# A change to a kernel

A Trainium2 kernel in raw Bass. Each change is traced through the code before it is run; then its result is given, and at the end why.

## The inputs

From the reference program:

~~~python
kernel_name = 'mk_adaln_d2_jaxref_r8_11a483'
~~~

The reference program's inputs, by name, type and shape:

~~~text
L0_attn_inputs: float32 [8, 1024, 128]
L0_attn_Wq: float32 [128, 32]
L0_attn_Wk: float32 [128, 32]
L0_attn_Wvdown: float32 [128, 32]
L0_attn_Wvup: float32 [32, 128]
L0_ffn_Wg: float32 [128, 128]
L0_ffn_bg: float32 [128]
L0_ffn_We: float32 [8, 128, 128]
L0_ffn_be: float32 [8, 128]
L0_c: float32 [8, 128]
L0_wmod: float32 [128, 768]
L1_attn_Wq: float32 [128, 128]
L1_attn_Wk: float32 [128, 128]
L1_attn_Wv: float32 [128, 128]
L1_attn_Wout: float32 [128, 128]
L1_attn_bout: float32 [128]
L1_ffn_W1: float32 [8, 512, 128]
L1_ffn_b1: float32 [8, 512]
L1_ffn_W2: float32 [8, 128, 512]
L1_ffn_b2: float32 [8, 128]
L1_c: float32 [8, 128]
L1_wmod: float32 [128, 768]
~~~

## The kernel

This version passes the check below. Parts that the changes do not touch are left out, as marked.

~~~python
import numpy as np
import concourse.bass as bass
import concourse.mybir as mybir
F32 = mybir.dt.float32
BF16 = mybir.dt.bfloat16
U32 = mybir.dt.uint32
ALU = mybir.AluOpType
ACT = mybir.ActivationFunctionType
AX = mybir.AxisListType
P = 128
B, N, C = 8, 1024, 128
T = N // P
D0 = 32
EXPERTS = 8
# ... lines 15 to 20 left out
NEG = float(np.finfo(np.float32).min)
PARTS = 3
Q_PART = (0, 0, 0, 1, 1, 2)
K_PART = (0, 1, 2, 0, 1, 0)
PRODUCTS = len(Q_PART)
K_MAX = PRODUCTS * 8
K_EXP = K_MAX + PARTS
ROW_HALF = 64
GROUP = 2
# ... lines 30 to 36 stand in the diff
BUFFERS = 3
def chunks(i):
    return [(c, min(BANK, (i + 1) * P - c)) for c in range(0, (i + 1) * P, BANK)]
# ... lines 40 to 47 stand in the diff
            out += ([("times_v_a", n - 3)] if n - 3 >= SPLIT_FROM else []) + [("times_v", n - 3)]
        if 2 <= n < T + 2:
            out += [("transpose_p", n - 2, c) for c in range(len(blocks(n - 2)))]
        if 1 <= n < T + 1:
# ... lines 52 to 59 stand in the diff
            out += [("hm", t + 1)]
# ... lines 61 to 73 stand in the diff
              "w2T": "act", "wff": "dve", "wout_mm": "dve", "channels_b": "act", "ffn": "dve", "nm": "act"}
SPLIT_FROM = 4
FRONT_FROM, FRONT_HALVES = -2 * (T + LEAD), 2 * PERIOD - 2
WEIGHTS_FROM, BACK_FROM = 90, 4
WORK = {"gates": 5, "channels": 6, "qk0": 10, "v0": 11, "scores": 4, "transpose_p": 6, "wg": 11, "onehotT": 8, "moe_a": 11,
        "moe": 10, "qk1": 11, "v1": 11, "nm": 1, "w2T": 6, "wff_a": 10, "wff": 12, "wout_mm": 11, "channels_b": 6, "ffn": 11}
ROOM, ROOM_MOST = (11, 1), 16
def work(stage):
    if stage[0] == "times_v_a":
        return 3 * ((stage[2] + 1) // 2)
    if stage[0] == "times_v":
        return 3 * (stage[2] + 2 - ((stage[2] + 1) // 2 if stage[2] >= SPLIT_FROM else 0))
    return WORK.get(stage[0], 0)
def make_plan():
    first = [(s[0], 0, *s[1:]) for s in front_stages() if s]
    last = [(s[0], B - 1, *s[1:]) for s in BACK if s]
    wanted = []
# ... lines 91 to 97 stand in the diff
            stages = front_stages()
            want(("front", b), stages, b, start, (end - start) / len(stages))
        want(("weights", b), BACK_WEIGHTS, b, 2 * b * PERIOD + WEIGHTS_FROM, 3)
        if b < B - 1:
            want(("back", b), BACK, b, 2 * (b + 1) * PERIOD + BACK_FROM, 2)
    plan, reached, free, room, room_at, held = {}, {}, -4 * PERIOD, 0, -4 * PERIOD, None
    waiting = sorted(wanted, key=lambda w: w[0])
    for h in range(-2 * LEAD, 2 * PAIRS * T + 2):
        room, filled, blocked, left = min(room + ROOM[h % 2], ROOM_MOST), False, set(), []
        for want_ in waiting:
            at, line, stage = want_
            fills = stage[0] in EMPTIED_BY or stage[0].endswith("_a")
            if at > h or line in blocked or fills and (filled or held not in (None, line) or room * 2 < work(stage)):
                blocked.add(line)
                left.append(want_)
                continue
            plan.setdefault(h, []).append(stage)
            if fills:
                filled, held, room = True, line if stage[0].endswith("_a") else None, room - work(stage)
        waiting = left
    assert not waiting
    return first, plan, last
class Side:
    def __init__(self, bank, filled, by, emptied, before):
        self.bank, self.filled, self.by, self.emptied, self.before = bank, filled, by, emptied, before
def side_table(first, plan, last):
    table, held, counts, filled = {}, {}, {"act": 0, "dve": 0}, 0
    steps = [s for at in sorted(plan) for s in plan[at]]
    for stages, banks in ((first, 2 * BUFFERS + 1), (steps, 1), (last, 2 * BUFFERS + 1)):
        n = 0
        for stage in stages:
            by = EMPTIED_BY.get(stage[0])
# ... lines 130 to 149 left out
    def wait_ge(self, sem, value):
        if value > self.waited.get(sem.name, 0):
            self.waited[sem.name] = value
            self.e.wait_ge(sem, value)
# ... lines 154 to 166 left out
def build(nc, ctx, x_in, Wq0, Wk0, Wvdown, Wvup, Wg, bg, We, be, c0, wmod0,
          Wq1, Wk1, Wv1, Wout, bout, W1, b1, W2, b2, c1, wmod1, consts, select, out):
    S = {name: ctx.enter_context(nc.semaphore(name)) for name in SEMAPHORES}
    first, plan, last = make_plan()
    side, before_steps = side_table(first, plan, last)
    unit_order, unit_at = unit_table()
    def sb(name, shape, dt=F32):
        return ctx.enter_context(nc.sbuf_tensor(name, shape, dt))
# ... lines 175 to 179 left out
    ident, tril, iota8 = const_sb[:, 0:P], const_sb[:, P:2 * P], const_sb[:, 2 * P:]
    ident_bf = sb("ident_bf", [P, P], BF16)
# ... lines 182 to 185 left out
    wg, we = sb("wg", [C, C]), sb("we", [C, EXPERTS, C])
# ... lines 187 to 192 left out
    gate_sb = sb("gate_sb", [B, 4, C])
    gates = [sb(f"gates{i}", [P, 4, C]) for i in range(3)]
    xs = [sb(f"x{i}", [P, T, C]) for i in range(4)]
    xn_f, hT_f = sb("xn_f", [P, T, C]), sb("hT_f", [C, N])
    st_f, mv_f, sm_f = sb("st_f", [P, T, 6]), sb("mv_f", [P, T, 2]), sb("sm_f", [P, 3, T])
    wv0b = sb("wv0b", [C, C])
    qk1_parts = [sb("q1_parts", [P, PARTS, N], BF16), sb("k1_parts", [P, PARTS, N], BF16)]
    qk0_parts = qk1_parts[0][0:2 * D0, :, :]
    rest = sb("rest", [P, N])
# ... lines 202 to 206 left out
    nm0, rs0 = sb("nm0", [P, T]), sb("rs0", [P, T])
# ... lines 208 to 211 left out
    onehot = sb("onehot", [P, T, PARTS, EXPERTS], BF16)
    onehotT = sb("onehotT", [PARTS * EXPERTS, N], BF16)
    masks = sb("masks", [C, EXPERTS, N], BF16)
    hm = [sb(f"hm{i}", [C, EXPERTS, P]) for i in range(2)]
    q_ops = sb("q_ops", [P, SLOTS, GROUP, N], BF16)
    k_ops = sb("k_ops", [P, SLOTS, GROUP, N], BF16)
# ... lines 218 to 225 stand in the diff
    sums = sb("sums", [HEADS * T, P])
    over_sums = sb("over_sums", [HEADS * DH, N])
    xn_b = sb("xn_b", [P, T, C])
    hT_b = sb("hT_b", [C, N])
    st_b, mv_b, sm_b = sb("st_b", [P, T, 6]), sb("mv_b", [P, T, 2]), sb("sm_b", [P, 3, T])
# ... lines 231 to 234 left out
    gate_s = w2_sb[0:B, :].rearrange("p (j c) -> p j c", c=C)
    c_sb, c_e = (hT_b[0:B, i * 2 * C:(i + 1) * 2 * C].rearrange("p (l c) -> p l c", c=C) for i in range(2))
    wvd, wvu, wvdT = hT_b[:, 512:512 + D0], hT_b[0:D0, 640:640 + C], hT_b[0:D0, 768:768 + C]
    be_f, be_r = o_sb[0:EXPERTS, 0:C], o_sb[0:EXPERTS, C:2 * C]
    be_parts = o_sb[0:EXPERTS, 2 * C:2 * C + PARTS * C // 2].bitcast(BF16).rearrange("p (r c) -> p r c", c=C)
    wff = sb("wff", [C, 2, C])
    woutb, boutb = sb("woutb", [C, C]), sb("boutb", [P, C])
    products_dram = nc.dram_tensor("products", [2, 2, HEADS, PRODUCTS, DH, N], BF16, kind="Internal").ap()
    masks_dram = nc.dram_tensor("masks_rows", [EXPERTS, N], BF16, kind="Internal").ap()
    attention_dram = nc.dram_tensor("attention", [2, HEADS, VW, N], F32, kind="Internal").ap()
# ... lines 245 to 250 stand in the diff
        return S[f"in_x{b % 4}"], 16 * (b // 4 + 1)
# ... lines 252 to 258 stand in the diff
        at = unit_at[kind, n]
        before = unit_order[at - BUFFERS] if at >= BUFFERS else None
        return buffers[at % BUFFERS], before
    def rows_of(hh, count):
        return slice(ROW_HALF * hh, ROW_HALF * hh + count)
    def tensor_program():
        e, pe = nc.tensor, Engine(nc.tensor, S["pe_own"])
        def empty(key):
            u = side[key]
            if u.before:
                pe.wait_ge(S["side_" + u.before.by], u.before.emptied)
            return psum[u.bank]
        def emptied(*key):
            u = side[key]
            pe.wait_ge(S["side_" + u.by], u.emptied)
# ... lines 274 to 279 left out
        for j in range(2):
            m = e.transpose(psum[0][:, j * B:(j + 1) * B], c_e[:, j, :], ident[0:B, 0:B])
# ... lines 282 to 301 left out
        e.transpose(psum[6][:, 0:B * KC], b1_nat[:, :], ident[0:B * KC, 0:B * KC]).then_inc(S["b1_transposed"], 1)
# ... lines 303 to 313 left out
        def channels(b, which, half):
            v = empty(("channels", b, which, half))
            pe.wait_ge(S["xn"], norm(b, which, half))
            transposes(v, xn_f, half)
        def qk0(b, half):
# ... lines 319 to 321 left out
            e.matmul(v[0:2 * D0, :], wqk0[:, :], hT_f[:, halves(half)[1]], start=True, stop=True).then_inc(S["side_filled"], 1)
# ... lines 323 to 360 left out
        def onehotT_stage(b):
            ohT = empty(("onehotT", b)).bitcast(BF16)
            pe.wait_ge(S["onehot"], b + 1)
            pe.wait_ge(S["ident_bf"], 1)
            for t in range(T):
                m = e.transpose(ohT[0:PARTS * EXPERTS, t * P:(t + 1) * P], onehot[:, t, :, :].rearrange("p r e -> p (r e)"), ident_bf[:, :])
            m.then_inc(S["side_filled"], 1)
        def moe_a(b, t):
            o = empty(("moe", b, t))[:, 0:C]
            emptied("onehotT", b)
            pe.wait_ge(S["be3_in"], PARTS * 16)
            e.matmul(o, onehotT[:, t * P:(t + 1) * P], be3[:, :], start=True, stop=False)
# ... lines 373 to 380 left out
        def qk1(b, w, half):
            v = empty(("qk1", b, w, half))
            emptied("channels", b, 2, half)
            e.matmul(v, wT1[:, w, :], hT_f[:, halves(half)[1]], start=True, stop=True).then_inc(S["side_filled"], 1)
        def v1_stage(b, half):
            v = empty(("v1", b, half))
            emptied("channels", b, 2, half)
            four(v, lambda j: hT_f[:, (4 * half + j) * P:(4 * half + j + 1) * P], wT1[:, 2, :])
        def nm_stage(pair):
# ... lines 390 to 396 stand in the diff
            for j in range(KC):
                m = e.transpose(v[:, j * P:(j + 1) * P], w2_sb[:, j * P:(j + 1) * P], ident)
            m.then_inc(S["side_filled"], 1)
        def wff_a(b):
            v = empty(("wff", b))[:, 0:C]
            emptied("w2T", b)
            for j in range(KC):
                e.matmul(v, w1_sb[:, j, :], w2T[:, j, :], start=j == 0, stop=j == KC - 1)
        def wff_stage(b):
            v = psum[side["wff", b].bank][:, 0:2 * C]
# ... lines 407 to 409 left out
        def wout_mm(b, half):
            v = empty(("wout_mm", b, half))
# ... lines 412 to 418 left out
        def ffn(b, half):
            v = empty(("ffn", b, half))
            emptied("channels_b", b, half)
            emptied("wff", b)
            four(v, lambda j: hT_b[:, (4 * half + j) * P:(4 * half + j + 1) * P], wff[:, 0, :])
        stages = {"gates": gates_stage, "channels": channels, "qk0": qk0, "v0": v0_stage, "scores": scores, "transpose_p": transpose_p,
                  "times_v_a": times_v_a, "times_v": times_v, "wg": wg_stage, "onehotT": onehotT_stage, "moe_a": moe_a, "moe": moe,
                  "qk1": qk1, "v1": v1_stage, "nm": nm_stage, "w2T": w2T_stage, "wff_a": wff_a, "wff": wff_stage, "wout_mm": wout_mm, "channels_b": channels_b, "ffn": ffn}
# ... lines 427 to 431 left out
        def max_scores(n):
            pair, i, half = n // (2 * T), n // 2 % T, n % 2
            slot, of = pair // GROUP % SLOTS, pair % GROUP
            buffer = buffer_of("max", n)
            pe.wait_ge(*operands(pair // GROUP))
# ... lines 437 to 440 left out
        def exp_scores(n):
            pair, kb, half = n // (2 * T), n // 2 % T, n % 2
            slot, of = pair // GROUP % SLOTS, pair % GROUP
# ... lines 444 to 467 left out
        for bank, u in before_steps.items():
            if bank:
                pe.wait_ge(S["side_" + u.by], u.emptied)
# ... lines 471 to 483 left out
    def scalar_program():
        e, act = nc.scalar, Engine(nc.scalar, S["act_own"])
        def filled(*key):
            act.wait_ge(S["side_filled"], side[key].filled)
# ... lines 488 to 493 left out
        e.copy(cT[:, :, :], psum[0][:, 0:2 * B].rearrange("p (l b) -> p l b", b=B)).then_inc(S["cT"], 1)
# ... lines 495 to 504 left out
        e.copy(b1T[:, :], psum[6][:, 0:B * KC]).then_inc(S["b1T"], 1)
        def gates_stage(b):
            v = filled("gates", b)
            if b >= 3:
                act.wait_ge(S["side_dve"], side["wff", b - 3].emptied)
                act.wait_ge(S["x2"], 2 * (b - 3) + 2)
            e.copy(gates[b % 3][:, :, :].rearrange("p j c -> p (j c)"), v).then_inc(S["side_act"], 1)
        def channels(b, which, half):
# ... lines 513 to 523 left out
        def qk0(b, half):
            v, cols = filled("qk0", b, half), halves(half)[1]
            act.wait_ge(S["parts0"], 16 * PRODUCTS * b)
            e.copy(qk0_parts[:, 0, cols], v[0:2 * D0, :])
            act.wait_ge(S["split"], 3 * b)
            e.copy(rest[0:2 * D0, cols], v[0:2 * D0, :]).then_inc(S["side_act"], 1)
        def v0_stage(b, half):
# ... lines 531 to 533 left out
            e.copy(v0[:, halves(half)[0], 0:C], four(v)).then_inc(S["side_act"], 1)
# ... lines 535 to 541 left out
        def softmax(b, i):
            s, n = s0[i % 2], (i + 1) * P
            start = P if i == T - 1 else 0
            act.wait_ge(S["nm0"], b * T + i + 1)
            e.activation(s[:, start:P + n], s[:, start:P + n], ACT.Exp, bias=nm0[:, i:i + 1]).then_inc(S["p0"], 1)
        def transpose_p(b, i, c):
            v, some = filled("transpose_p", b, i, c), blocks(i)[c]
            before = (b, i - 2) if i >= 2 else (b - 1, i + T - 2)
# ... lines 550 to 561 stand in the diff
                act.wait_ge(S["side_filled"], side["moe", b - 1, T - 1].filled)
                act.wait_ge(S["masks_out"], 16 * b)
            e.copy(onehotT[:, :], v.bitcast(BF16)[0:PARTS * EXPERTS, :]).then_inc(S["side_act"], 1)
        def moe(b, t):
            v = filled("moe", b, t)
            act.wait_ge(S["gp"], b + 1)
            act.wait_ge(S["gexp"], b + 1)
            e.activation(xn_f[:, t, :], v[:, 0:C], ACT.Relu, scale=gp[:, t:t + 1]).then_inc(S["side_act"], 1)
        def qk1(b, w, half):
            v, cols = filled("qk1", b, w, half), halves(half)[1]
# ... lines 572 to 577 left out
            if w:
                act.wait_ge(S["side_filled"], side["channels", b, 2, 1].filled)
                r = xn_f[:, :, :].rearrange("p t c -> p (t c)")
            else:
                act.wait_ge(S["nm0"], (b + 1) * T)
                r = rest
            e.copy(r[:, cols], v).then_inc(S["side_act"], 1)
        def v1_stage(b, half):
            v = filled("v1", b, half)
            act.wait_ge(S["pv_done"], (b - 1) * PERIOD)
            e.copy(v1[b % 2][:, halves(half)[0], :, 0:DH], v.rearrange("p (t h d) -> p t h d", t=4, d=DH)).then_inc(S["side_act"], 1)
        def nm_stage(pair):
# ... lines 590 to 592 left out
            e.copy(nm_rows[pair % 2][:, :], v).then_inc(S["side_act"], 1)
        def w2T_stage(b):
            v = filled("w2T", b)
            if b:
                act.wait_ge(S["side_filled"], side["wff", b - 1].filled)
            e.copy(w2T[:, :, :].rearrange("p k c -> p (k c)"), v).then_inc(S["side_act"], 1)
        def channels_b(b, half):
# ... lines 600 to 603 left out
            e.activation(hT_b[:, halves(half)[1]], v, ACT.Identity, scale=modT[:, 1, 3, b:b + 1], bias=modT[:, 1, 2, b:b + 1]).then_inc(S["side_act"], 1)
        stages = {"gates": gates_stage, "channels": channels, "qk0": qk0, "v0": v0_stage, "scores": scores, "softmax": softmax,
                  "transpose_p": transpose_p, "gating": gating, "onehotT": onehotT_stage, "moe": moe, "qk1": qk1, "v1": v1_stage,
                  "nm": nm_stage, "w2T": w2T_stage, "channels_b": channels_b}
# ... lines 608 to 612 left out
        def copy_values(pair):
            act.wait_ge(S["pv_done"], T * (pair + 1))
            act.wait_ge(S["attention_out"], 64 * pair)
            act.wait_ge(S["be3_in"], PARTS * 16)
# ... lines 617 to 620 left out
        for h in range(-2 * LEAD, PAIRS * UNITS + 2):
            if 0 <= h < PAIRS * UNITS:
                exps(h)
            if h > 1 and h % UNITS == 1:
                copy_values(h // UNITS - 1)
# ... lines 626 to 631 left out
    def vector_program():
        e, dve = nc.vector, Engine(nc.vector, S["dve_own"])
        def after(instruction):
            dve.wait_ge(dve.own, dve.tally(instruction))
        def filled(*key):
            dve.wait_ge(S["side_filled"], side[key].filled)
            return psum[side[key].bank]
        def four(v):
# ... lines 640 to 667 stand in the diff
            for half in range(HALVES):
                if which == 1:
                    dve.wait_ge(S["side_filled"], side["channels", b, 0, half].filled)
# ... lines 671 to 678 stand in the diff
        e.tensor_tensor(c_e[:, :, :], c_e[:, :, :], c_sb[:, :, :], op=ALU.mult).then_inc(S["c_silu"], 1)
        apply(0, 0)
        e.tensor_copy(ident_bf[:, :], ident).then_inc(S["ident_bf"], 1)
        dve.wait_ge(S["mod_mm"], 1)
        mod_view = psum[1][:, 0:2 * 4 * B].rearrange("p (l j b) -> p l j b", l=2, j=4)
        e.tensor_copy(modT[:, :, 0::2, :], mod_view[:, :, 0::2, :])
        e.tensor_scalar(modT[:, :, 1::2, :], mod_view[:, :, 1::2, :], 1.0, None, ALU.add).then_inc(S["mod"], 1)
        dve.wait_ge(S["gate_mm"], 1)
        gate_view = psum[2][0:B, :].rearrange("p (j c) -> p j c", c=C)
        flat, sign2 = gate_sb[:, :, :].rearrange("p j c -> p (j c)"), gate_s.rearrange("p j c -> p (j c)")
        e.tensor_scalar(gate_s, gate_view, 0.0, 2.0, ALU.is_ge, ALU.mult)
        after(e.tensor_copy(gate_sb[:, :, :], gate_view))
        after(e.scalar_tensor_tensor(flat, sign2, -1.0, flat, ALU.add, ALU.mult))
        after(e.tensor_scalar(flat, flat, 0.25, None, ALU.max))
        e.scalar_tensor_tensor(flat, sign2, -1.0, flat, ALU.add, ALU.mult).then_inc(S["gate"], 1)
# ... lines 694 to 697 left out
        after(e.tensor_copy(be_parts[:, 0, :], be_f[:, :]))
        after(e.tensor_tensor(be_r[:, :], be_f[:, :], be_parts[:, 0, :], op=ALU.subtract))
        after(e.tensor_copy(be_parts[:, 1, :], be_r[:, :]))
        e.tensor_tensor(be_parts[:, 2, :], be_r[:, :], be_parts[:, 1, :], op=ALU.subtract).then_inc(S["be_split"], 1)
        def split(parts, r, rows_):
            after(e.tensor_tensor(r[0:rows_, :], r[0:rows_, :], parts[0:rows_, 0, :], op=ALU.subtract))
            after(e.tensor_scalar(parts[0:rows_, 1, :], r[0:rows_, :], 1.0, 0.0, ALU.mult, ALU.add))
            e.tensor_tensor(parts[0:rows_, 2, :], r[0:rows_, :], parts[0:rows_, 1, :], op=ALU.subtract).then_inc(S["split"], 1)
        def ops0(b):
            if b:
                return
            dve.wait_ge(S["side_act"], side["qk0", b, 1].emptied)
            split(qk0_parts, rest, 2 * D0)
        def parts(b, w):
            if b:
                return
            dve.wait_ge(S["side_act"], side["qk1", b, w, 1].emptied)
            split(qk1_parts[w], xn_f[:, :, :].rearrange("p t c -> p (t c)") if w else rest, P)
# ... lines 716 to 723 stand in the diff
        def times_v(b, i):
            o, x = filled("times_v", b, i), xs[b % 4]
            after(e.reciprocal(rs0[:, i:i + 1], o[:, C:C + 1]))
            e.scalar_tensor_tensor(x[:, i, :], o[:, 0:C], rs0[:, i:i + 1], x[:, i, :], ALU.mult, ALU.add).then_inc(S["side_dve"], 1)
        def wg_stage(b, half):
# ... lines 729 to 745 stand in the diff
                dve.wait_ge(S["side_filled"], side["moe", b - 1, T - 1].filled)
            e.tensor_tensor(onehot[:, :, :, :], iota8.unsqueeze(1).unsqueeze(1).broadcast_to([P, T, PARTS, EXPERTS]),
                            eidx_f[:, :].unsqueeze(2).unsqueeze(3).broadcast_to([P, T, PARTS, EXPERTS]), op=ALU.is_equal).then_inc(S["onehot"], 1)
        def over_gating(b):
            dve.wait_ge(S["gexp"], b + 1)
            e.reciprocal(gp[:, :], gsum[:, :]).then_inc(S["gp"], 1)
# ... lines 752 to 758 stand in the diff
            if b:
                dve.wait_ge(S["side_filled"], side["ffn", b - 1, 1].filled)
                dve.wait_ge(S["x_wff"], b)
            e.tensor_tensor(wff[:, :, :], v[:, 0:2 * C].rearrange("p (j c) -> p j c", c=C),
                            gates[b % 3][:, 3, :].unsqueeze(1).broadcast_to([P, 2, C]), op=ALU.mult).then_inc(S["side_dve"], 1)
# ... lines 764 to 766 left out
        def numerators(b, half):
            if b < B - 1:
# ... lines 769 to 771 left out
            cols = halves(half)[1]
            e.tensor_tensor(numer[:, cols], numer[:, cols], over_sums[:, cols], op=ALU.mult).then_inc(S["numer"], 1)
        def wout_mm(b, half):
# ... lines 775 to 783 stand in the diff
            for half in range(HALVES):
                dve.wait_ge(S["side_filled"], side["channels_b", b - 1, half].filled)
                norm_apply(xs[b % 4], xn_b, sm_b, half, (S["small_b"], 2 * b + half + 1), S["xn_b"])
        def ffn(b, half):
            v, x, tiles = filled("ffn", b, half), xs[b % 4], halves(half)[0]
# ... lines 789 to 795 stand in the diff
            dve.wait_ge(S["max_filled"], n + 1)
# ... lines 797 to 803 stand in the diff
                row_max(h + 2 * LEAD)
            for name, *at in plan.get(h, ()):
# ... lines 806 to 810 left out
    def gpsimd_program():
        e, pool = nc.gpsimd, Engine(nc.gpsimd, S["pool_own"])
        def after(instruction):
# ... lines 814 to 820 stand in the diff
            e.tensor_scalar(sm[:, 0, tiles], mv[:, tiles, 0], -1.0, 0.0, ALU.mult, ALU.add)
            after(e.tensor_scalar(sm[:, 1, tiles], mv[:, tiles, 1], 1.0, EPS, ALU.mult, ALU.add))
            e.tensor_tensor(sm[:, 2, tiles], sm[:, 1, tiles], minus_half[:, tiles], op=ALU.pow).then_inc(signal, 1)
        def norm_apply(src, xn, sm, half, small, signal):
            pool.wait_ge(*small)
            tiles = halves(half)[0]
# ... lines 827 to 833 stand in the diff
                pool.wait_ge(S["xn"], norm(b, which - 1, half))
            norm_small(mv_f, sm_f, half, S["small"])
        def apply(b, which):
            if b == 0:
                return
            for half in range(HALVES):
                if which == 0:
                    pool.wait_ge(S["split"], 3 * b)
                if which == 1:
                    pool.wait_ge(S["side_filled"], side["channels", b, 0, half].filled)
# ... lines 844 to 851 stand in the diff
            if b:
                pool.wait_ge(S["side_filled"], side["v0", b - 1, 1].filled)
            e.tensor_tensor(wv0b[:, :], wv0[:, :], gates[b % 3][:, 0, :], op=ALU.mult).then_inc(S["wv0b"], 1)
        def split(parts, r, rows_):
            after(e.tensor_tensor(r[0:rows_, :], r[0:rows_, :], parts[0:rows_, 0, :], op=ALU.subtract))
            after(e.tensor_scalar(parts[0:rows_, 1, :], r[0:rows_, :], 1.0, 0.0, ALU.mult, ALU.add))
            e.tensor_tensor(parts[0:rows_, 2, :], r[0:rows_, :], parts[0:rows_, 1, :], op=ALU.subtract).then_inc(S["split"], 1)
        def ops0(b):
            if b:
                pool.wait_ge(S["side_act"], side["qk0", b, 1].emptied)
                split(qk0_parts, rest, 2 * D0)
        def parts(b, w):
            if b:
                pool.wait_ge(S["side_act"], side["qk1", b, w, 1].emptied)
                split(qk1_parts[w], xn_f[:, :, :].rearrange("p t c -> p (t c)") if w else rest, P)
        def later(b):
            pool.wait_ge(S["side_act"], side["v0", b, 1].emptied)
# ... lines 869 to 871 left out
            after(e.tensor_scalar(v0_later[:, T - 2, :], v0[:, T - 1, :], 1.0, 0.0, ALU.mult, ALU.add))
            for i in range(T - 3, -1, -1):
                m = e.tensor_tensor(v0_later[:, i, :], v0_later[:, i + 1, :], v0[:, i + 1, :], op=ALU.add)
                if i:
                    after(m)
            m.then_inc(S["later"], 1)
        def scores(b, i, c):
            s, n = s0[i % 2], (i + 1) * P
            if c == 0 and i < T - 1:
                before = (b, i - 2) if i >= 2 else (b - 1, i + T - 2)
                if before[0] >= 0:
                    pool.wait_ge(S["side_filled"], side["transpose_p", *before, len(blocks(before[1])) - 1].filled)
# ... lines 884 to 892 stand in the diff
            pool.wait_ge(S["masks_in"], 32 * b + 32)
            if (b, t) >= (0, 2):
# ... lines 895 to 898 left out
            e.tensor_tensor(hm[t % 2][:, :, :], masks[:, :, cols], hT_f[:, cols].unsqueeze(1).broadcast_to([C, EXPERTS, P]),
                            op=ALU.mult).then_inc(S["hm"], 1)
        def residual(b, q):
            tiles, x = halves(q)[0], xs[b % 4]
            pool.wait_ge(S["side_act"], side["moe", b, 4 * q + 3].emptied)
            after(e.tensor_tensor(xn_f[:, tiles, :], xn_f[:, tiles, :], gates[b % 3][:, 1, :].unsqueeze(1).broadcast_to([P, 4, C]), op=ALU.mult))
            e.tensor_tensor(x[:, tiles, :], x[:, tiles, :], xn_f[:, tiles, :], op=ALU.add).then_inc(S["x2"], 1)
        def nm_stage(pair):
# ... lines 907 to 916 stand in the diff
            pool.wait_ge(S["wT1"], 1)
            if b:
                pool.wait_ge(S["side_filled"], side["wout_mm", b - 1, 1].filled)
            e.tensor_tensor(woutb[:, :], wT1[:, 3, :], gate[:, 2, :], op=ALU.mult)
            e.tensor_tensor(boutb[:, :], bout_rows[:, :], gate[:, 2, :], op=ALU.mult).then_inc(S["wout"], 1)
        def x_bias(b):
            x = xs[b % 4]
            pool.wait_ge(S["wout"], b + 1)
            pool.wait_ge(S["xn"], norm(b, 2, 1))
            e.tensor_tensor(x[:, :, :], x[:, :, :], rows(boutb[:, :]), op=ALU.add).then_inc(S["x_bias"], 1)
        def numerators(b, half):
            if b == B - 1:
                return
            pool.wait_ge(S["numer_in"], 16 * (b + 1))
# ... lines 931 to 937 stand in the diff
            if b == B - 1:
                return
            for half in range(HALVES):
                if b:
                    pool.wait_ge(S["side_filled"], side["channels_b", b - 1, half].filled)
                norm_apply(xs[b % 4], xn_b, sm_b, half, (S["small_b"], 2 * b + half + 1), S["xn_b"])
        def x_wff(b):
            x = xs[b % 4]
            pool.wait_ge(S["side_dve"], side["wff", b].emptied)
            pool.wait_ge(S["xn_b"], 2 * b + 2)
            e.tensor_tensor(x[:, :, :], x[:, :, :], rows(wff[:, 1, :]), op=ALU.add).then_inc(S["x_wff"], 1)
        stages = {"gates": gates_stage, "stats": stats, "apply": apply, "ops0": ops0, "parts": parts, "later": later, "scores": scores,
# ... lines 950 to 956 stand in the diff
                if name in stages:
                    stages[name](*at)
# ... lines 959 to 961 left out
    def sync_program():
        e, sp = nc.sync, Engine(nc.sync, None)
        def load_x(b):
            if b >= 4:
                sp.wait_ge(S[f"out{b % 2}"], 32 * ((b - 4) // 2 + 1))
            e.dma_start(xs[b % 4][:, :, :], x_in[b].rearrange("(t p) c -> p t c", p=P)).then_inc(S[f"in_x{b % 4}"], 16)
        load_x(0)
        for dst, src in ((c_sb[:, 0, :], c0), (c_sb[:, 1, :], c1), (const_sb[:, :], consts)):
            e.dma_start(dst, src).then_inc(S["in_c"], 16)
        for dst, src in ((wmod[0][:, :, :], wmod0.rearrange("k (j c) -> k j c", c=C)),
                         (wmod[1][:, :, :], wmod1.rearrange("k (j c) -> k j c", c=C)),
                         (wvd[:, :], Wvdown), (wvu[:, :], Wvup)):
            e.dma_start(dst, src).then_inc(S["in_first"], 16)
        for dst, src in ((wqk0[:, 0:D0], Wq0), (wqk0[:, D0:], Wk0), (sel[:, :, :], select.rearrange("k (b p) -> k b p", p=P)),
                         (wg[:, :], Wg), (bg_rows[:, :], bg.partition_broadcast(P)),
# ... lines 977 to 980 left out
            e.dma_start(dst, src).then_inc(S["in_rest"], 16)
# ... lines 982 to 985 left out
        def ops0(b):
            sp.wait_ge(S["split"], 3 * b + 1)
# ... lines 988 to 991 left out
            for dst, src in ((q0_ops[0:D0, :, :], lo[:, 0:2, :]), (q0_ops[D0:2 * D0, 0, :], lo[:, 1, :]),
# ... lines 993 to 995 left out
                e.dma_start(dst, src).then_inc(S["ops0_in"], 16)
        def parts(b, w):
            sp.wait_ge(S["split"], 3 * b + 2 + w)
# ... lines 999 to 1001 left out
            for r, part in enumerate((Q_PART, K_PART)[w]):
                e.dma_start(products_dram[b % 2, w, :, r, :, :], qk1_parts[w][:, part, :]).then_inc(S[f"parts{w}"], 16)
        def masks_out(b):
            sp.wait_ge(S["side_act"], side["onehotT", b].emptied)
            sp.wait_ge(S["masks_in"], 32 * b)
            e.dma_start(masks_dram, onehotT[0:EXPERTS, :]).then_inc(S["masks_out"], 16)
        def masks_load(b):
            sp.wait_ge(S["masks_out"], 16 * (b + 1))
            sp.wait_ge(S["hm"], b * T)
            for half in range(HALVES):
                cols = halves(half)[1]
                e.dma_start(masks[:, :, cols], masks_dram[:, cols].unsqueeze(0).broadcast_to([C, EXPERTS, BANK])).then_inc(S["masks_in"], 16)
        def load_operands(g):
            b, slot, p0 = g // GROUPS, g % SLOTS, (g % GROUPS) * GROUP
            sp.wait_ge(S["operands_set"], 1)
            if g >= SLOTS:
                sp.wait_ge(S["exp_filled"], 2 * T * GROUP * (g - SLOTS + 1))
            for w, ops in enumerate((q_ops, k_ops)):
                sp.wait_ge(S[f"parts{w}"], 16 * PRODUCTS * (b + 1))
                for hh in range(2):
                    src = products_dram[b % 2, w].rearrange("(p k) r d n -> k (r d) p n", k=2)[hh, :, p0:p0 + GROUP, :]
                    e.dma_start(ops[rows_of(hh, K_MAX), slot, :, :], src).then_inc(S[f"operands{slot}"], 16)
        def nm_stage(pair):
# ... lines 1025 to 1034 stand in the diff
            if b >= 2:
                sp.wait_ge(S["numer_in"], 16 * (b - 1))
                sp.wait_ge(S["sums_in"], 16 * (b - 1))
            for hh in range(2):
                for half in range(HALVES):
                    q = 32 * (2 * hh + half)
                    e.dma_start(attention_dram[b % 2, 2 * hp + hh, :, halves(half)[1]], o_sb[q:q + VW, :]).then_inc(S["attention_out"], 16)
        def load_w12(b):
            if b:
                sp.wait_ge(S["side_filled"], side["wff", b - 1].filled)
# ... lines 1045 to 1048 left out
        def sums_load(b):
            sp.wait_ge(S["attention_out"], 64 * (b + 1) * HEADS // 2)
            if b:
                sp.wait_ge(S["side_filled"], side["wout_mm", b - 1, 1].filled)
# ... lines 1053 to 1063 left out
        def ffn(b, half):
            tiles = halves(half)[0]
            sp.wait_ge(S["side_dve"], side["ffn", b, half].emptied)
            e.dma_start(out[b].rearrange("(t p) c -> p t c", p=P)[:, tiles, :], xs[b % 4][:, tiles, :]).then_inc(S[f"out{b % 2}"], 16)
            if half and b + 4 < B:
                load_x(b + 4)
        stages = {"ops0": ops0, "parts": parts, "masks_out": masks_out, "masks_load": masks_load, "nm": nm_stage, "load_w12": load_w12, "sums_load": sums_load,
                  "sums_spread": sums_spread, "ffn": ffn}
        for name, *at in first:
            if name in stages:
                stages[name](*at)
        load_x(2)
        load_x(3)
        for h in range(-2 * LEAD, PAIRS * UNITS + 2):
            lead, within = divmod(h + 2 * LEAD, UNITS)
            if within == 0:
                if lead == 0:
                    load_operands(0)
                elif lead % GROUP == GROUP - 1 and lead // GROUP + 1 < B * GROUPS:
                    load_operands(lead // GROUP + 1)
            if h > 1 and h % UNITS == 1:
                values_out(h // UNITS - 1)
            for name, *at in plan.get(h, ()):
                if name in stages:
                    stages[name](*at)
# ... lines 1089 to 1091 left out
        for half in range(2):
            sp.wait_ge(S[f"out{half}"], 32 * (B // 2))
            sp.wait_ge(S[f"parts{half}"], 16 * PRODUCTS * B)
# ... lines 1095 to 1102 left out
def kernel(**inputs):
# ... lines 1104 to 1109 left out
    arrays["consts"] = np.concatenate([np.eye(P, dtype=np.float32), np.tril(np.ones((P, P), np.float32)), iota], axis=1)
# ... lines 1111 to 1117 left out
~~~

## The check

Each version is built for the chip and then run in the instruction-level simulator with its race detector on. The run must end, and the outputs must be finite and agree with the reference within bounds. A version can fail by a data race, a semaphore race, a deadlock, NaN or inf, wrong values, a read of memory that it has not written, or a refusal by the build. The simulator fills memory that was never written with NaN and refuses most reads of bytes that still belong to an earlier tile.

## Change 1, to the kernel above

~~~diff
--- before.py
+++ after.py
@@ -30,7 +30,7 @@
 GROUPS = HEADS // 2 // GROUP
 SLOTS = 3
 VW = DH + 1
-LEAD = 14
+LEAD = 16
 PAIRS = B * HEADS // 2
 PERIOD = T * HEADS // 2
 UNITS = 2 * T
@@ -40,8 +40,10 @@
 def blocks(i):
     some = list(range(1 if i == T - 1 else 0, i + 2))
     return [some[c:c + 4] for c in range(0, len(some), 4)]
+def quarters(*stage):
+    return [(*stage, half, part) for half in range(2) for part in range(2)]
 def front_stages():
-    out = [("gates",), ("stats", 0, 0), ("stats", 0, 1), ("apply", 0), (), (), (), ("channels", 0, 0), ("channels", 0, 1),
+    out = [("gates",), *quarters("stats", 0), ("apply", 0), (), (), (), ("channels", 0, 0), ("channels", 0, 1),
            ("qk0", 0), ("qk0", 1), ("ops0",), ("v0", 0), ("v0", 1), ("later",), (), ()]
     for n in range(T + 3):
         if n >= 3:
@@ -52,8 +54,10 @@
             out += [("softmax", n - 1)]
         if n < T:
             out += [("scores", n, c) for c in range(len(chunks(n)))]
-    out += [("stats", 1, 0), ("stats", 1, 1), ("apply", 1), (), (), (), ("channels", 1, 0), ("channels", 1, 1),
-            ("wg", 0), ("wg", 1), ("top",), ("index",), ("onehotT",), ("masks_out",), ("gating",), ("masks_load",), ("over_gating",), (), (), (), ()]
+    out += [*quarters("stats", 1), ("apply", 1), (), (), (), ("channels", 1, 0), ("channels", 1, 1),
+            ("wg", 0), ("wg", 1), *quarters("top"), ("index", 0, 0), ("index", 0, 1), ("gating", 0, 0), ("index", 1, 0),
+            ("gating", 0, 1), ("index", 1, 1), ("onehot",), ("onehotT",), ("masks_out",), ("gating", 1, 0),
+            ("masks_load",), ("gating", 1, 1), ("over_gating",), (), (), (), ()]
     out += [("hm", 0)]
     for t in range(T):
         if t < T - 1:
@@ -61,13 +65,13 @@
         out += [("moe_a", t), ("moe", t)]
         if t % 4 == 3:
             out += [("residual", t // 4)]
-    out += [(), ("stats", 2, 0), ("stats", 2, 1), ("apply", 2), (), (), (), ("channels", 2, 0), ("channels", 2, 1)]
+    out += [(), *quarters("stats", 2), ("apply", 2), (), (), (), ("channels", 2, 0), ("channels", 2, 1)]
     for w in range(2):
         out += [("qk1", w, 0), ("qk1", w, 1), ("parts", w)]
     return out + [("v1", 0), ("v1", 1)]
 BACK_WEIGHTS = [("load_w12",), (), (), ("wout",), ("w2T",), ("wff_a",), ("wff",), ("x_bias",)]
 BACK = [("sums_load",), (), ("sums",), (), ("sums_spread",), ("numerators", 0), ("numerators", 1), (), ("wout_mm", 0),
-        ("wout_mm", 1), ("stats_b", 0), ("stats_b", 1), ("apply_b",), ("x_wff",), (), (), (),
+        ("wout_mm", 1), *quarters("stats_b"), ("apply_b",), ("x_wff",), (), (), (),
         ("channels_b", 0), ("channels_b", 1), ("ffn", 0), ("ffn", 1)]
 EMPTIED_BY = {"gates": "act", "channels": "act", "qk0": "act", "v0": "act", "scores": "act", "transpose_p": "act",
               "times_v": "dve", "wg": "dve", "onehotT": "act", "moe": "act", "qk1": "act", "v1": "act",
@@ -91,7 +95,7 @@
     def want(line, stages, b, start, each):
         wanted.extend((start + k * each, line, (s[0], b, *s[1:])) for k, s in enumerate(stages) if s)
     for pair in range(PAIRS):
-        want(("nm", pair), [("maxima",), (), (), ("nm",)], pair, UNITS * (pair + 1) - 2 * LEAD, 1)
+        want(("nm", pair), [("maxima",), ("nm",)], pair, UNITS * (pair + 1) - 2 * LEAD, 7)
     for b in range(B):
         if b:
             start, end = max(-2 * LEAD, FRONT_FROM + (b - 1) * 2 * PERIOD), FRONT_FROM + (b - 1) * 2 * PERIOD + FRONT_HALVES
@@ -218,8 +222,8 @@
     v1 = [sb(f"v1_{i}", [P, T, HEADS, VW]) for i in range(2)]
     p_sb = [sb(f"p{i}", [P, 2, BANK]) for i in range(4)]
     mx = [sb(f"row_max{i}", [P, 2, T, HALVES]) for i in range(2)]
-    nm, nm_r = sb("nm", [P, 2 * T]), sb("nm_r", [P, 2 * T])
-    nm_parts = sb("nm_parts", [P, PARTS, 2 * T], BF16)
+    nm, nm_r = sb("nm", [P, 2, T]), sb("nm_r", [P, 2, T])
+    nm_parts = sb("nm_parts", [P, 2, PARTS, T], BF16)
     nm_rows = [sb(f"nm_rows{i}", [PARTS * 2 * T, P], BF16) for i in range(2)]
     o_sb = sb("o_sb", [P, BANK])
     numer = sb("numer", [HEADS * DH, N])
@@ -245,6 +249,8 @@
     over_sums_dram = nc.dram_tensor("over_sums_rows", [HEADS, N], F32, kind="Internal").ap()
     def rows(tile):
         return tile.unsqueeze(1).broadcast_to([P, T, C])
+    def two(half, part):
+        return range(4 * half + 2 * part, 4 * half + 2 * part + 2)
     def halves(half):
         return slice(4 * half, 4 * half + 4), slice(half * BANK, (half + 1) * BANK)
     def loaded(b):
@@ -252,7 +258,7 @@
     def operands(g):
         return S[f"operands{g % SLOTS}"], 4 * 16 * (g // SLOTS + 1)
     def maxima_in(pair):
-        return S[f"maxima{pair % 2}"], 2 * PARTS * 16 * (pair // 2 + 1)
+        return S[f"maxima{pair % 2}"], 2 * 16 * (pair // 2 + 1)
     def norm(b, which, half):
         return 2 * (3 * b + which) + half + 1
     def unit(kind, n):
@@ -390,7 +396,7 @@
             v = empty(("nm", pair)).bitcast(BF16)[0:PARTS * 2 * T, 0:P]
             pe.wait_ge(S["nm_split"], pair + 1)
             pe.wait_ge(S["ident_bf"], 1)
-            e.transpose(v, nm_parts[:, :, :].rearrange("p r h -> p (r h)"), ident_bf[:, :]).then_inc(S["side_filled"], 1)
+            e.transpose(v, nm_parts[:, :, :, :].rearrange("p h r i -> p (h r i)"), ident_bf[:, :]).then_inc(S["side_filled"], 1)
         def w2T_stage(b):
             v = empty(("w2T", b))
             pe.wait_ge(S["w12_in"], 32 * (b + 1))
@@ -550,12 +556,13 @@
             if before[0] >= 0:
                 act.wait_ge(S["side_filled"], side["times_v", *before].filled)
             e.copy(p0T[i % 2][:, some[0]:some[-1] + 1, :].rearrange("p k q -> p (k q)"), v[:, 0:len(some) * P]).then_inc(S["side_act"], 1)
-        def gating(b):
-            act.wait_ge(S["index"], b + 1)
+        def gating(b, half, part):
+            act.wait_ge(S["index"], 4 * b + 2 * half + part + 1)
             act.wait_ge(S["ngmx"], b + 1)
-            for t in range(T):
+            for t in two(half, part):
                 m = e.activation(xn_f[:, t, :], xn_f[:, t, :], ACT.Exp, bias=ngmx[:, t:t + 1], accum_out=gsum[:, t:t + 1])
-            m.then_inc(S["gexp"], 1)
+            if half and part:
+                m.then_inc(S["gexp"], 1)
         def onehotT_stage(b):
             v = filled("onehotT", b)
             if b:
@@ -640,28 +647,28 @@
             return v.rearrange("p (t c) -> p t c", c=C)
         e.memset(minus_half[:, :], -0.5).then_inc(S["half_ready"], 1)
         e.memset(v0[:, :, C:C + 1], 1.0).then_inc(S["v0_ones"], 1)
-        def norm_stats(src, st, mv, half, signal):
-            tiles = halves(half)[0]
-            for t in range(tiles.start, tiles.stop):
+        def norm_stats(src, st, mv, half, part, signal):
+            for t in two(half, part):
                 m = e.bn_stats(st[:, t, :], src[:, t, :])
             after(m)
-            for t in range(tiles.start, tiles.stop):
+            for t in two(half, part):
                 m = e.bn_aggr(mv[:, t, :], st[:, t, :])
-            m.then_inc(signal, 1)
+            if part:
+                m.then_inc(signal, 1)
         def norm_apply(src, xn, sm, half, small, signal):
             dve.wait_ge(*small)
             tiles = halves(half)[0]
             for t in range(tiles.start, tiles.stop):
                 m = e.tensor_scalar(xn[:, t, :], src[:, t, :], sm[:, 0, t:t + 1], sm[:, 2, t:t + 1], ALU.add, ALU.mult)
             m.then_inc(signal, 1)
-        def stats(b, which, half):
+        def stats(b, which, half, part):
             if which == 0:
                 dve.wait_ge(*loaded(b))
             if which == 1:
                 dve.wait_ge(S["side_dve"], side["times_v", b, T - 1].emptied)
             if which == 2:
                 dve.wait_ge(S["x2"], 2 * b + 2)
-            norm_stats(xs[b % 4], st_f, mv_f, half, S["stats"])
+            norm_stats(xs[b % 4], st_f, mv_f, half, part, S["stats"])
         def apply(b, which):
             if b:
                 return
@@ -671,8 +678,8 @@
                 if which == 2:
                     dve.wait_ge(S["x2"], 2 * b + 2)
                 norm_apply(xs[0], xn_f, sm_f, half, (S["small"], norm(b, which, half)), S["xn"])
-        stats(0, 0, 0)
-        stats(0, 0, 1)
+        for half, part in ((0, 0), (0, 1), (1, 0), (1, 1)):
+            stats(0, 0, half, part)
         dve.wait_ge(S["c_exp"], 1)
         after(e.tensor_scalar(c_e[:, :, :], c_e[:, :, :], 1.0, None, ALU.add))
         after(e.reciprocal(c_e[:, :, :], c_e[:, :, :]))
@@ -716,8 +723,6 @@
         def softmax(b, i):
             s, n = s0[i % 2], (i + 1) * P
             dve.wait_ge(S["masked"], b * T + i + 1)
-            dve.wait_ge(S["split"], 3 * b + 1)
-            after(e.tensor_scalar(rest[:, 0:n], s[:, P:P + n], 0.0, NEG, ALU.is_equal, ALU.mult))
             after(e.tensor_tensor_reduce(out=s[:, P:P + n], in0=s[:, P:P + n], in1=rest[:, 0:n], scale=1.0, scalar=NEG,
                                          op0=ALU.add, op1=ALU.max, accum_out=mx0[:, i:i + 1]))
             e.tensor_scalar(nm0[:, i:i + 1], mx0[:, i:i + 1], -1.0, None, ALU.mult).then_inc(S["nm0"], 1)
@@ -729,17 +734,18 @@
             v = filled("wg", b, half)
             dve.wait_ge(S["side_filled"], side["channels", b, 1, 1].filled)
             e.tensor_tensor(xn_f[:, halves(half)[0], :], four(v), bg_rows[:, :].unsqueeze(1).broadcast_to([P, 4, C]), op=ALU.add).then_inc(S["side_dve"], 1)
-        def top(b):
-            dve.wait_ge(S["side_dve"], side["wg", b, 1].emptied)
-            for t in range(T):
+        def top(b, half, part):
+            dve.wait_ge(S["side_dve"], side["wg", b, half].emptied)
+            for t in two(half, part):
                 m = e.max(top8[:, t, :], xn_f[:, t, :])
             m.then_inc(S["top"], 1)
-        def index(b):
-            dve.wait_ge(S["top"], b + 1)
-            for t in range(T):
+        def index(b, half, part):
+            dve.wait_ge(S["top"], 4 * b + 2 * half + part + 1)
+            for t in two(half, part):
                 m = e.max_index(idx8[:, t, :], top8[:, t, :], xn_f[:, t, :])
             m.then_inc(S["index"], 1)
-            dve.wait_ge(S["index"], b + 1)
+        def onehot_stage(b):
+            dve.wait_ge(S["index"], 4 * b + 4)
             after(e.tensor_scalar(eidx[:, :], idx8[:, :, 0], EXPERTS - 1, None, ALU.bitwise_and))
             after(e.tensor_copy(eidx_f[:, :], eidx[:, :]))
             if b:
@@ -752,7 +758,7 @@
         def maxima(pair):
             dve.wait_ge(S["max_done"], 2 * T * (pair + 1))
             dve.wait_ge(S["nm_split"], pair)
-            e.tensor_reduce(nm[:, :], mx[pair % 2][:, :, :, :].rearrange("p h t k -> p (h t) k"), axis=AX.X, op=ALU.max, negate=True).then_inc(S["nm"], 1)
+            e.tensor_reduce(nm[:, :, :], mx[pair % 2][:, :, :, :], axis=AX.X, op=ALU.max, negate=True).then_inc(S["nm"], 1)
         def wff_stage(b):
             v = filled("wff", b)
             dve.wait_ge(S["side_act"], side["gates", b].emptied)
@@ -775,9 +781,9 @@
             v, x, tiles = filled("wout_mm", b, half), xs[b % 4], halves(half)[0]
             dve.wait_ge(S["x_bias"], b + 1)
             e.tensor_tensor(x[:, tiles, :], four(v), x[:, tiles, :], op=ALU.add).then_inc(S["side_dve"], 1)
-        def stats_b(b, half):
+        def stats_b(b, half, part):
             dve.wait_ge(S["side_dve"], side["wout_mm", b, half].emptied)
-            norm_stats(xs[b % 4], st_b, mv_b, half, S["stats_b"])
+            norm_stats(xs[b % 4], st_b, mv_b, half, part, S["stats_b"])
         def apply_b(b):
             if b < B - 1:
                 return
@@ -789,7 +795,7 @@
             dve.wait_ge(S["x_wff"], b + 1)
             e.tensor_tensor(x[:, tiles, :], four(v), x[:, tiles, :], op=ALU.add).then_inc(S["side_dve"], 1)
         stages = {"stats": stats, "apply": apply, "ops0": ops0, "parts": parts, "softmax": softmax, "times_v": times_v, "wg": wg_stage,
-                  "top": top, "index": index, "over_gating": over_gating, "maxima": maxima, "wff": wff_stage,
+                  "top": top, "index": index, "onehot": onehot_stage, "over_gating": over_gating, "maxima": maxima, "wff": wff_stage,
                   "sums": sums_stage, "numerators": numerators, "wout_mm": wout_mm, "stats_b": stats_b, "apply_b": apply_b, "ffn": ffn}
         def row_max(n):
             pair, i, half = n // (2 * T), n // 2 % T, n % 2
@@ -797,7 +803,7 @@
             dve.wait_ge(S["nm"], pair - 1)
             e.tensor_reduce(mx[pair % 2][:, :, i, half], unit("max", n)[0][:, :, :], axis=AX.X, op=ALU.max).then_inc(S["max_done"], 1)
         for name, *at in first:
-            if name in stages and (name, *at) not in (("stats", 0, 0, 0), ("stats", 0, 0, 1), ("apply", 0, 0)):
+            if name in stages and (name, *at) not in (*quarters("stats", 0, 0), ("apply", 0, 0)):
                 stages[name](*at)
         for h in range(-2 * LEAD, PAIRS * UNITS + 2):
             if h + 2 * LEAD < PAIRS * UNITS:
@@ -814,7 +820,7 @@
             pool.wait_ge(pool.own, pool.tally(instruction))
         for hh in range(2):
             after(e.memset(k_ops[ROW_HALF * hh + 32:ROW_HALF * (hh + 1), :, :, :], 1.0))
-        e.memset(nm_r[:, :], 0.0).then_inc(S["operands_set"], 1)
+        e.memset(nm_r[:, :, :], 0.0).then_inc(S["operands_set"], 1)
         pool.wait_ge(S["operands_set"], 1)
         def norm_small(mv, sm, half, signal):
             tiles = halves(half)[0]
@@ -827,7 +833,9 @@
             for t in range(tiles.start, tiles.stop):
                 m = e.tensor_scalar(xn[:, t, :], src[:, t, :], sm[:, 0, t:t + 1], sm[:, 2, t:t + 1], ALU.add, ALU.mult)
             m.then_inc(signal, 1)
-        def stats(b, which, half):
+        def stats(b, which, half, part):
+            if not part:
+                return
             pool.wait_ge(S["half_ready"], 1)
             pool.wait_ge(S["stats"], norm(b, which, half))
             if b == 0 and which:
@@ -844,8 +852,8 @@
                 if which == 2:
                     pool.wait_ge(S["x2"], 2 * b + 2)
                 norm_apply(xs[b % 4], xn_f, sm_f, half, (S["small"], norm(b, which, half)), S["xn"])
-        stats(0, 0, 0)
-        stats(0, 0, 1)
+        stats(0, 0, 0, 1)
+        stats(0, 0, 1, 1)
         def gates_stage(b):
             pool.wait_ge(S["side_act"], side["gates", b].emptied)
             pool.wait_ge(S["wv0"], 1)
@@ -884,9 +892,14 @@
                 e.memset(s[:, 0:P], NEG)
             if c == len(chunks(i)) - 1:
                 pool.wait_ge(S["side_act"], side["scores", b, i, c].emptied)
-                e.tensor_tensor(s[:, n:n + P], s[:, n:n + P], tril, op=ALU.mult).then_inc(S["masked"], 1)
-        def top(b):
-            pool.wait_ge(S["top"], b + 1)
+                after(e.tensor_tensor(s[:, n:n + P], s[:, n:n + P], tril, op=ALU.mult))
+                pool.wait_ge(S["split"], 3 * b + 1)
+                pool.wait_ge(S["nm0"], b * T + i)
+                e.tensor_scalar(rest[:, 0:n], s[:, P:P + n], 0.0, NEG, ALU.is_equal, ALU.mult).then_inc(S["masked"], 1)
+        def top(b, half, part):
+            if not (half and part):
+                return
+            pool.wait_ge(S["top"], 4 * b + 4)
             e.tensor_scalar(ngmx[:, :], top8[:, :, 0], -1.0, 0.0, ALU.mult, ALU.add).then_inc(S["ngmx"], 1)
         def hm_stage(b, t):
             pool.wait_ge(S["side_act"], side["channels", b, 1, t // 4].emptied)
@@ -907,10 +920,10 @@
             pool.wait_ge(S["nm"], pair + 1)
             if pair:
                 pool.wait_ge(S["side_filled"], side["nm", pair - 1].filled)
-            after(e.tensor_scalar(nm_parts[:, 0, :], nm[:, :], 1.0, 0.0, ALU.mult, ALU.add))
-            after(e.tensor_tensor(nm_r[:, :], nm[:, :], nm_parts[:, 0, :], op=ALU.subtract))
-            after(e.tensor_scalar(nm_parts[:, 1, :], nm_r[:, :], 1.0, 0.0, ALU.mult, ALU.add))
-            e.tensor_tensor(nm_parts[:, 2, :], nm_r[:, :], nm_parts[:, 1, :], op=ALU.subtract).then_inc(S["nm_split"], 1)
+            after(e.tensor_scalar(nm_parts[:, :, 0, :], nm[:, :, :], 1.0, 0.0, ALU.mult, ALU.add))
+            after(e.tensor_tensor(nm_r[:, :, :], nm[:, :, :], nm_parts[:, :, 0, :], op=ALU.subtract))
+            after(e.tensor_scalar(nm_parts[:, :, 1, :], nm_r[:, :, :], 1.0, 0.0, ALU.mult, ALU.add))
+            e.tensor_tensor(nm_parts[:, :, 2, :], nm_r[:, :, :], nm_parts[:, :, 1, :], op=ALU.subtract).then_inc(S["nm_split"], 1)
         def wout_stage(b):
             gate = gates[b % 3]
             pool.wait_ge(S["side_act"], side["gates", b].emptied)
@@ -931,7 +944,9 @@
             pool.wait_ge(S["over_sums_in"], 16 * (b + 1))
             cols = halves(half)[1]
             e.tensor_tensor(numer[:, cols], numer[:, cols], over_sums[:, cols], op=ALU.mult).then_inc(S["numer"], 1)
-        def stats_b(b, half):
+        def stats_b(b, half, part):
+            if not part:
+                return
             pool.wait_ge(S["stats_b"], 2 * b + half + 1)
             norm_small(mv_b, sm_b, half, S["small_b"])
         def apply_b(b):
@@ -950,7 +965,7 @@
                   "top": top, "hm": hm_stage, "residual": residual, "nm": nm_stage, "wout": wout_stage, "x_bias": x_bias, "numerators": numerators,
                   "stats_b": stats_b, "apply_b": apply_b, "x_wff": x_wff}
         for name, *at in first:
-            if name in stages and (name, *at) not in (("stats", 0, 0, 0), ("stats", 0, 0, 1)):
+            if name in stages and (name, *at) not in quarters("stats", 0, 0):
                 stages[name](*at)
         for h in range(-2 * LEAD, PAIRS * UNITS + 2):
             for name, *at in plan.get(h, ()):
@@ -1025,10 +1040,9 @@
             buf, slot, of = pair % 2, pair // GROUP % SLOTS, pair % GROUP
             sp.wait_ge(S["side_act"], side["nm", pair].emptied)
             for hh in range(2):
-                for j in range(PARTS):
-                    at, row = ROW_HALF * hh + K_MAX + j, (2 * j + hh) * T
-                    dst = q_ops[at:at + 1, slot, of, :].rearrange("o (i q) -> o i q", q=P)
-                    e.dma_start(dst, nm_rows[buf][row:row + T, :]).then_inc(S[f"maxima{buf}"], 16)
+                at = ROW_HALF * hh + K_MAX
+                dst = q_ops[at:at + PARTS, slot, of, :].rearrange("r (i q) -> r i q", q=P)
+                e.dma_start(dst, nm_rows[buf][PARTS * T * hh:PARTS * T * (hh + 1), :]).then_inc(S[f"maxima{buf}"], 16)
         def values_out(pair):
             b, hp = divmod(pair, HEADS // 2)
             sp.wait_ge(S["pv_copied"], pair + 1)
~~~

### Trace

1. The hunks, in order.
- `LEAD` goes from 14 to 16.
- `quarters` is added. It splits stats, stats_b and top; index and gating are split the same way by hand, and "onehot" becomes its own stage.
- `nm` is planned 7 halves after maxima.
- `nm`, `nm_r` and `nm_parts` get the layout (h, r, i). `maxima_in` counts 32 per pair.
- `two` is added. Gating, stats, top and index work on two tiles; `S["top"]` and `S["index"]` count 4 per batch.
- The mask into `rest` moves from vector `softmax` to gpsimd `scores`.
- The row maxima go out with one DMA per `hh`.

2. Is the new nm layout consistent? The transpose flattens `p h r i`, so row = 24·hh + 8·r + i. The sync DMA takes rows 24·hh to 24·hh+23 into q_ops partitions 64·hh+48 to +50, as r, (i q). Each r gets 8 rows of 128 in order. Two DMAs give 32, which matches `2 * 16`. On the DRAM-free DMA the destination partition is dim 0, as the Trainium skill's DMA rules require. Closed.

3. Does moving the mask leave `rest` unordered? gpsimd waits on `split` 3b+1 (the ops0 reader is done), on `nm0` b·T+i (softmax i-1 has finished reading `rest`), and uses `after` on the tril multiply. Vector waits on `masked` b·T+i+1. The qk1 write to `rest` waits on `nm0` (b+1)·T. Softmax i-1 does not need mask i, so there is no cycle. Closed. The operands are SBUF only, legal for GpSimd.

4. Do the quarters miscount? Stats signal only when `part` is 1, once per half, so `norm` still fits. Index waits on top 4b+2·half+part+1. Gating waits on its own quarter's index and on `ngmx`, which needs all four tops. Gating (0,0) overwrites only tiles 0 and 1, whose index is done. `gexp` is one per batch. Onehot waits on index 4b+4. Closed.

5. What do LEAD and the longer front list do to the plan? The printed shapes fix the sizes: K_MAX=48 rows are (r d) with r=6, so DH=8; in `v1`, 512/4 values per tile give HEADS=16. So PERIOD=64, UNITS=16, GROUPS=4.

The front list now holds 19 (to the two blanks after later) + 45 (attention: 4 times_v_a, 8 times_v, 13 transpose_p, 8 softmax, 12 scores) + 33 (to before hm 0) + 1 + 25 + 11 + 6 + 2 = 142 entries. It held 126.

For b=1: FRONT_FROM=-48, start=max(-32,-48)=-32, end=-48+126=78, spacing 110/142=0.7746.

6. What deadline does sync set? `load_operands(lead // GROUP + 1)` runs at `within == 0` before the plan's stages of the same h. At h=80, (80+32)=112 gives lead 7, so it is `load_operands(4)`, b=1. It waits for `parts0` and `parts1` >= 16·6·2 = 192. The second 96 of `parts1` come from the sync stage `parts(1, 1)`. That stage must be planned at h<=79, or it stands behind the wait on the same queue.

7. When is `parts(1,1)` planned? Room gains 11 on even h and 1 on odd h, capped at 16. One fill is allowed per h, and it needs 2·room >= work. moe_a 0 is entry 99, at 44.69, so h=45. Taking the full room of 16 there is the best case. Times: moe_a 1 is entry 102, at 47.01, hence not at 47. The nm of pair 4 is wanted at 55, that of pair 5 at 71.

Room after each fill:
- 45: a0, 5. 46: moe0, 6. 48: a1, 5. 49: moe1 (6·2>=10), -4.
- 50: a2 (7·2>=11), -4. 52: moe2, -2. 54: a3, -1. 56: moe3, 1 (nm is kept out by `held`).
- 57: room 2, a4 does not fit, nm 4 fills, 1. 58: a4, 1. 60: moe4, 3.
- 62: a5, 4. 63: moe5 (5·2>=10), -5. 64: a6 (6·2>=11), -5. 66: moe6, -3.
- 68: a7, -2. 70: moe7, 0.

8. The tail. Channels (1,2,0) is entry 132, at 70.25. At h=71 room is 1, too little for 6, and nm 5 takes the 1.
- 72: channels half 0, 5. 73: channels half 1, 0.
- 74: qk1 (0,0), 0. 75: room 1, none. 76: qk1 (0,1), 1, then parts(1,0).
- 77: room 2, none. 78: qk1 (1,0), 2. 79: room 3, and 6 < 11, blocked.
- 80: room 14, qk1 (1,1), then `parts(1,1)`.

So `parts(1,1)` lands at h=80, one half too late.

9. Is this count in conflict with the passing version? There the spacing is 110/126=0.873, start -28, and hm 0 is entry 83. moe_a 0 is at 46.2, h=47. The same walk gives a1 at 49, moe1 at 50, a2 at 52, moe2 at 54, a3 at 56, moe3 at 58, a4 at 60, moe4 at 62, a5 at 63, moe5 at 64, a6 at 66, moe6 at 68, a7 at 70, moe7 at 72. Channels go at 74 and 75, qk1 at 76, 78, 80 and 82. Its `load_operands(4)` is at h=84, since 84+28=112. 82 is before 84, so the old plan holds. The new blanks and quarters push the moe block about two halves later relative to the deadline, and that is the margin.

10. Could anything else raise `parts1` to 192? Only `sync_program.parts` increments it, and batch 0 gives 96. The sync queue therefore stops at `load_operands(4)` with `parts1`=96. The DMAs behind it never start; `operands1` stays short, so tensor's `max_scores` for pair 8 waits, and every later stage follows. `make_plan` asserts only that nothing is left waiting, so it does not object.

11. Later batches use spacing 126/142=0.887 with the deadline 128 halves after start. hm 0 comes at about 86, leaving 42 halves for 224 work at 6 each, so they look safe.

12. Forecast: the data paths close, and the one fault met is certain on every schedule: the sync queue waits at h=80 for DMAs it would issue later. The residual doubt is the hand-run room count, whose margin is one half. A deadlock is expected.

Verdict before the run: it deadlocks (chance of passing: 12 in 100).

### Result

The version deadlocked.

~~~text
DeadlockException: Deadlock detected!
simulate(): machine quiescent with 12 timeline(s) still parked — deadlock:
  Core 0: SP waits for an instruction of its own.
  Core 0: SP is stuck at I-22062 (DMACopy, kernel.py:1038): parts1 (Sem161) is 96 and must be >= 192. SP I-22065 (DMACopy, kernel.py:1018) would add 16, but comes 2 instructions after this wait, on the same engine; 41 more instructions would add to it.
  Core 0: PE is stuck at I-1650 (Matmult, kernel.py:453): maxima0 (Sem174) is 96 and must be >= 128. SP I-22077 (DMACopy, kernel.py:1045) would add 16, but comes 12 instructions after I-22062, where SP is stuck; 57 more instructions would add to it.
  Core 0: ACT is stuck at I-12254 (Activation, kernel.py:619): exp_filled (Sem164) is 96 and must be >= 97. PE I-1651 (Matmult, kernel.py:453) would add 1, but comes 1 instruction after I-1650, where PE is stuck; 927 more instructions would add to it.
  Core 0: PL is stuck at I-20169 (TensorTensor, kernel.py:895): side_act (Sem137) is 116 and must be >= 117.
~~~

## Trying a fix

Steps 6 to 10 found it: SP's `parts1` 96 against 192 is `load_operands(4)`; PE, ACT and PL follow. The load should come later in its pair. Step 11 is too hopeful: batch 2 reaches the same tie at 208, and `nm` 12, wanted at 183, lands at 193, after its exps at 192.

~~~diff
--- before.py
+++ after.py
@@ -96,5 +96,5 @@
         wanted.extend((start + k * each, line, (s[0], b, *s[1:])) for k, s in enumerate(stages) if s)
     for pair in range(PAIRS):
-        want(("nm", pair), [("maxima",), ("nm",)], pair, UNITS * (pair + 1) - 2 * LEAD, 7)
+        want(("nm", pair), [("maxima",), ("nm",)], pair, UNITS * (pair + 1) - 2 * LEAD, 3)
     for b in range(B):
         if b:
@@ -1091,9 +1091,8 @@
         for h in range(-2 * LEAD, PAIRS * UNITS + 2):
             lead, within = divmod(h + 2 * LEAD, UNITS)
-            if within == 0:
-                if lead == 0:
-                    load_operands(0)
-                elif lead % GROUP == GROUP - 1 and lead // GROUP + 1 < B * GROUPS:
-                    load_operands(lead // GROUP + 1)
+            if lead == 0 and within == 0:
+                load_operands(0)
+            elif within == UNITS // 2 and lead % GROUP == GROUP - 1 and lead // GROUP + 1 < B * GROUPS:
+                load_operands(lead // GROUP + 1)
             if h > 1 and h % UNITS == 1:
                 values_out(h // UNITS - 1)
~~~

`load_operands(4)` moves to h=88, after `parts(1, 1)` at 80 and before `max_scores` of pair 8 at 96; batch 2 gets 216 against 208. With 3 halves after `maxima`, `nm` 12 is wanted at 179, ahead of moe_a 4, and lands near 186, before 192. No count or buffer changes. The risk is the hand-run room in later batches, where attention, weights and back stages compete. A pass is likelier than another late stage. Chance of passing: 77 in 100.

The patched version passed the check.

The run confirms that the late load clears the stop at 80, and no later batch stops; no chip ran it. It cures the fault, giving up 8 halves of load lead and the change's 7-half gap before `nm`, which goes back to 3. The tie at 208 and `nm` 12 at 193 are hand counts, and the `nm` hunk, tested only with the other, is not proven needed. The forecast that `nm` 12 "lands near 186" is off: by the printed room rule it is wanted at 179 and finds room 2 there, while `ffn` and moe_a 3 are still blocked, so it lands at 179. `make_plan` still checks neither order.

## Why change 1 failed

A queue cannot pass a wait whose only missing increments come from instructions behind it. The rule comes from code and message. Before the change nothing enforced the order: a margin of two halves in the plan kept `parts(1, 1)` ahead of the load. A chip would hang too; the Trainium skill's page on debugging hangs lists unsatisfiable waits as a cause.

The trace in hindsight. The cause was right. Steps 6 to 8 decided it; the counts 142 and 126 and both room walks recount correctly. Step 1 gives `nm` and `nm_r` the layout (h, r, i), which is false: both are `[P, 2, T]`, (h, i), and only `nm_parts` has r; nothing later rests on it. Step 7 names the wrong guard at 56: moe3 clears `held` there, and `filled` is what keeps `nm` out; the room count is unaffected. Step 9, "The new blanks and quarters", is false: no blank was added, all 16 new entries are real stages. Step 10, "tensor's `max_scores` for pair 8 waits", is false as the point where PE stops: it is stuck in `exp_scores` on `maxima_in(6)`, whose DMAs stand behind SP's stop. Step 11 ("look safe") left out the `channels_b`, `ffn` and `nm` stages that share the room in those 42 halves, so it was a guess; by the hand count batch 2 ties at 208 and is not safe. The same run supports the closings of steps 2 to 4, in the simulator.

To carry over. When stages are added to a list spread over a fixed span, or a lead changes, recompute for the first batch and for a steady one where each planned producer lands against the hard-coded step that waits for it on the same queue, directly or through another engine.
